# A change to a kernel

A Trainium2 kernel in raw Bass. Each change is traced through the code before it is run; then its result is given, and at the end why.

## The inputs

From the reference program:

~~~python
kernel_name = 'mk_adaln_ffn_d1_seqx_r4_c89a0a'
_drawn_inputs = setup_inputs
def setup_inputs(seed: int=0):
    np.random.seed(seed)
    _w = jnp.asarray
    def _rec_inputs():
        import jax
        import jax.numpy as jnp
        _rk = jax.random.key(seed)
        x = 7.22e-05 + 1 * jax.random.normal(jax.random.fold_in(_rk, 1), (16, 256, 512), jnp.float32)
        _lenS = 256 - jax.random.randint(jax.random.fold_in(_rk, 7), (16,), 0, max(1, 256 // 4) + 1, jnp.int32)
        _lenS2 = 256 - jax.random.randint(jax.random.fold_in(_rk, 8), (16,), 0, max(1, 256 // 4) + 1, jnp.int32)
        cond_2048 = jax.random.bernoulli(jax.random.fold_in(_rk, 11), 0.5063, (16, 512)).astype(jnp.float32)
        return (x, cond_2048)
    x, cond_2048 = _rec_inputs()
    def _L0_cond_setup():
        import jax, jax.numpy as jnp
        import numpy as np
        NH = 8
        NEG = -1e+30
        key = jax.random.key(seed)
        k1, k2, k3, k4 = jax.random.split(key, 4)
        B, D, T = (4, 256, 512)
        x = jax.random.normal(k1, (B, D, T), dtype=jnp.float32)
        mask = jax.random.randint(k2, (B, T), 0, 2).astype(jnp.float32)
        lim = float(np.sqrt(6.0 / (D + D)))
        Wq = jax.random.uniform(k3, (D, D), dtype=jnp.float32, minval=-lim, maxval=lim)
        Wo = jax.random.uniform(k4, (D, D), dtype=jnp.float32, minval=-lim, maxval=lim)
        return {'x': x, 'mask': mask, 'Wq': Wq, 'Wo': Wo}
    _L0_cond_all = _L0_cond_setup()
    _L0_cond_in = {k: v for k, v in _L0_cond_all.items() if k in ('Wq', 'Wo')}
    del _L0_cond_all
    def _L0_ffn_setup():
        import jax, jax.numpy as jnp
        import numpy as np
        B, S, D, I, E, K = (4, 256, 512, 256, 8, 2)
        key = jax.random.key(seed)
        ks = jax.random.split(key, 7)
        def w(k, shape, fan_in):
            return jax.random.normal(k, shape, dtype=jnp.float32) * fan_in ** (-0.5)
        return {'hidden_states': jax.random.normal(ks[0], (B, S, D), dtype=jnp.float32), 'router_w': w(ks[1], (D, E), D), 'gate_up_w': w(ks[2], (E, D, 2 * I), D), 'down_w': w(ks[3], (E, I, D), I), 'shared_gate_w': w(ks[4], (D, I), D), 'shared_up_w': w(ks[5], (D, I), D), 'shared_down_w': w(ks[6], (I, D), I)}
    _L0_ffn_all = _L0_ffn_setup()
    _L0_ffn_in = {k: v for k, v in _L0_ffn_all.items() if k in ('router_w', 'gate_up_w', 'down_w', 'shared_gate_w', 'shared_up_w', 'shared_down_w')}
    del _L0_ffn_all
    return {'x': x, 'cond_2048': cond_2048, 'L0_cond_Wq': _L0_cond_in['Wq'], 'L0_cond_Wo': _L0_cond_in['Wo'], 'L0_ffn_router_w': _L0_ffn_in['router_w'], 'L0_ffn_gate_up_w': _L0_ffn_in['gate_up_w'], 'L0_ffn_down_w': _L0_ffn_in['down_w'], 'L0_ffn_shared_gate_w': _L0_ffn_in['shared_gate_w'], 'L0_ffn_shared_up_w': _L0_ffn_in['shared_up_w'], 'L0_ffn_shared_down_w': _L0_ffn_in['shared_down_w']}
def setup_inputs(seed=0):
    import zlib
    import numpy as np
    out = dict(_drawn_inputs(seed))
    spreads = {}
    factors = {}
    for name, (base, spread) in spreads.items():
        noise = np.random.default_rng([zlib.crc32(name.encode()), seed]).standard_normal(out[name].shape)
        drawn = base * np.exp(spread * noise) if base else spread * noise
        out[name] = jnp.asarray(drawn.astype(out[name].dtype))
    for name, factor in factors.items():
        out[name] = (out[name] * factor).astype(out[name].dtype)
    return out
~~~

## The kernel

This version passes the check below. Parts that the changes do not touch are left out, as marked.

~~~python
from contextlib import ExitStack
import numpy as np
import concourse.bass as bass
from concourse import mybir
ALU = mybir.AluOpType
ACT = mybir.ActivationFunctionType
AX = mybir.AxisListType
F32 = mybir.dt.float32
F32R = mybir.dt.float32r
I32 = mybir.dt.int32
P = 128
BANK = 512
DK = 32
# ... lines 14 to 22 stand in the diff
BANK_OF = dict([(m[0], m[-1]) for m in MISC + MISC_SETUP + MISC_TAIL])
def misc_list(kind):
    return [m for m in MISC
            if not (kind == FIRST and m[0].startswith("prev"))
            and not (kind == PENULT and m[0] == "proj0")
            and not (kind == LAST and m[0] in ("proj0", "proj1", "v0", "max0"))]
def in_bank(uses, name):
    return [m[0] for m in uses if m[-1] == BANK_OF[name]]
def misc_count(b, kind, name):
    before = len(in_bank(MISC_SETUP, name))
    if kind != FIRST:
        middles = b - 2 if kind == LAST else b - 1
        before = before + len(in_bank(misc_list(FIRST), name)) + len(in_bank(misc_list(MIDDLE), name)) * middles
    if kind == LAST:
        before = before + len(in_bank(misc_list(PENULT), name))
    return before + in_bank(misc_list(kind), name).index(name)
def setup_count(name):
    return in_bank(MISC_SETUP, name).index(name)
# ... lines 41 to 44 left out
def build(nc, x, cond, wq, wo, router_w, gate_up_w, down_w, sh_gate_w, sh_up_w, sh_down_w, out):
    B, D, T = x.shape
    E, _, F2 = gate_up_w.shape
    I = F2 // 2
    KD = D // P
    KT = T // P
    NQ = T // P
    G = D // P
    TOKENS = B * D
    TT = TOKENS // P
# ... lines 55 to 57 left out
    with ctx:
        def sb(name, shape, dt=F32):
            return ctx.enter_context(nc.sbuf_tensor(name, shape, dt))
        def sem(name):
            return ctx.enter_context(nc.semaphore(name))
        bank = [ctx.enter_context(nc.psum_tensor(f"bank{i}", [P, BANK], F32)) for i in range(8)]
# ... lines 64 to 68 left out
        shared_loaded = sem("shared_loaded")
        attention = ExitStack()
        ctx.enter_context(attention)
        def sb(name, shape, dt=F32):
            return attention.enter_context(nc.sbuf_tensor(name, shape, dt))
        HPU = 4
        NJ = HPU * NQ
# ... lines 76 to 78 left out
        R_MASK, R_MAX = 3 * DK, 3 * DK + 1
        K_LOGIT, K_ALL = 3 * DK, R_MAX + 2
        STACK_LOADS, MASK_LOADS, MAX_LOADS, SPLIT_STORES = 16 * 6, 16 * 2, 16 * 2, 16 * 2
        ADDS = 6
        logit_bank, key_bank, ctx_bank, misc = bank[0:2], bank[2:4], bank[4:6], bank[6:8]
        w_nat = sb("w_nat", [P, 2, KD, D])
# ... lines 85 to 94 stand in the diff
        qm = sb("qm", [P, T])
        q_hi = [sb(f"q_hi{g}", [P, T], F32R) for g in range(G)]
        q_lo = [sb(f"q_lo{g}", [P, T], F32R) for g in range(G)]
        q_stack = [[sb(f"q_stack{par}_{g}", [P, HPU, T], F32R) for g in range(G)] for par in range(2)]
        k_stack = [[sb(f"k_stack{par}_{g}", [P, HPU, T], F32R) for g in range(G)] for par in range(2)]
# ... lines 100 to 104 left out
        probsT = sb("probsT", [P, NJ, T])
        key_sum = [sb(f"key_sum{g}", [P, HPU, T]) for g in range(G)]
        sums_turned = sb("sums_turned", [P, T // DK, DK])
        inv_sum = sb("inv_sum", [P, T // DK])
        inv_wide = sb("inv_wide", [P, T])
# ... lines 110 to 122 stand in the diff
        max_loaded = [[sem(f"max_loaded{par}_{g}") for g in range(G)] for par in range(2)]
        ident_cleared = sem("ident_cleared")
        ident_ready = sem("ident_ready")
        ones_ready = sem("ones_ready")
        written = [sem(f"misc_written{i}") for i in range(2)]
        emptied = [sem(f"misc_emptied{i}") for i in range(2)]
        qm_ready = sem("qm_ready")
        hi_ready = sem("hi_ready")
        lo_ready = sem("lo_ready")
        logits_written = sem("logits_written")
        logits_reduced = sem("logits_reduced")
        max_hi_ready = sem("max_hi_ready")
        keys_written = sem("keys_written")
        probs_ready = sem("probs_ready")
        weighed = sem("weighed")
        added = sem("added")
        inv_chain = sem("inv_chain")
        normalised = sem("normalised")
        hidden_stored = sem("hidden_stored")
        pool_waits_passed = sem("pool_waits_passed")
        sp_waits_passed = sem("sp_waits_passed")
# ... lines 144 to 152 left out
        def is_int(n, m):
            return isinstance(n, int) and n == m
        def exists(kind, g, du):
            return not (kind == PENULT and g + du > 3) and not (kind == LAST and g + du > 1)
        def place(b, par, g, du):
            db, gg = divmod(g + du, G)
            return b + db, (par + db) % 2, gg
        def nth(b, par, each):
            return (b - par) // 2 * each + each if isinstance(b, int) else each // 2 * b + (each - each // 2 * par)
        def tail(name):
# ... lines 163 to 179 stand in the diff
                    b2, par2, _ = place(b, par, g, -2)
                    sp.wait_ge(stack_loaded[par2][g], nth(b2, par2, STACK_LOADS))
                    passed()
                ready, src, dst = ((hi_ready, q_hi, hi_dram), (lo_ready, q_lo, lo_dram))[part]
                sp.wait_ge(ready, u + 1)
                passed()
                sp.dma_start(dst[g, :, :, :].rearrange("h d t -> (h d) t"), src[g][:, :].bitcast(F32))\
                    .then_inc(split_stored, 16)
            def load_stacks(b, par, g):
                u = 2 * b + g
                if not (isinstance(u, int) and u < 4):
                    sp.wait_ge(keys_written, NJ * (u - 3))
# ... lines 192 to 202 stand in the diff
                                 mask_dram[i, bass.ds(b, 1), :].unsqueeze(1).broadcast_to([1, HPU, T]))\
                        .then_inc(mask_row_loaded[par][g], 16)
            def load_max(par, g, name, count):
                sp.wait_ge(emptied[BANK_OF[name]], count + 1)
                passed()
                for i, part in enumerate((max_hi, max_lo)):
                    dst = q_stack[par][g][R_MAX + i:R_MAX + i + 1, :, :]
# ... lines 210 to 236 stand in the diff
            load_mask_row(0, 0, 1)
            store_split(1, 1, 0, 0)
            store_split(1, 1, 0, 1)
            load_max(0, 0, "first_max0", setup_count("first_max0"))
            for dst, src in zip(shared_in, (sh_gate_w, sh_up_w)):
                sp.dma_start(dst[:, :, :], src.rearrange("(k p) i -> p k i", p=P)).then_inc(shared_loaded, 16)
# ... lines 243 to 263 stand in the diff
            def passed():
                pool.sem_inc(pool_waits_passed, 1)
            nc.gpsimd.memset(ident[:, :], 0.0).then_inc(ident_cleared, 1)
            pool.wait_ge(ident_cleared, 1)
            nc.gpsimd.affine_select(out=ident[:, :], in_=ident[:, :], compare_op=ALU.not_equal, fill=1.0,
                                    base=0, pattern=[[-1, P]], channel_multiplier=1).then_inc(ident_ready, 1)
            pool.wait_ge(mask_loaded, 16)
            nc.gpsimd.tensor_scalar(mask_k[:, :], mask_rows[:, :], MASK_NEG, -MASK_NEG, ALU.mult, ALU.add)\
                .then_inc(mask_split, 1)
            def lower(b, g):
# ... lines 274 to 280 stand in the diff
                    .then_inc(lo_ready, 1)
            def add_probs(b, g, k, pair):
                u = 2 * b + g
                pool.wait_ge(probs_ready, NJ * u + HPU * k + 2 * pair + 2)
# ... lines 285 to 288 left out
                if k == 1:
                    if not (isinstance(u, int) and u < 2):
                        pool.wait_ge(normalised, u - 1)
# ... lines 292 to 295 left out
                    passed()
                    nc.gpsimd.tensor_tensor(total, total, probs(k), ALU.add).then_inc(added, 1)
            for u in range(3):
                lower(*divmod(u, G))
# ... lines 300 to 306 stand in the diff
                            add_probs(b, g, k, pair)
            rows(pool, body)
        @block.tensor
# ... lines 310 to 374 stand in the diff
                        j = (route, [done("prev_hidT0"), done("prev_hidT1")])
                    elif name.startswith("prev_hidT"):
# ... lines 377 to 387 stand in the diff
                nc.tensor.matmul(logit_bank[i % 2][:, :], q_stack[par][g][0:K_LOGIT, h, q * P:(q + 1) * P],
                                 k_stack[par][g][0:K_LOGIT, h, :], start=True, stop=True).then_inc(logits_written, 1)
            def find_keys(b, par, g, j):
                n = NJ * (2 * b + g) + j
                k, h = divmod(j, HPU)
                if j == 0:
                    pe.wait_ge(mask_row_loaded[par][g], nth(b, par, MASK_LOADS))
                    pe.wait_ge(max_loaded[par][g], nth(b, par, MAX_LOADS))
                if not (isinstance(n, int) and n < 2):
                    pe.wait_ge(probs_ready, n - 1)
                nc.tensor.matmul(key_bank[j % 2][:, :], k_stack[par][g][0:K_ALL, h, k * P:(k + 1) * P],
                                 q_stack[par][g][0:K_ALL, h, :], start=True, stop=True).then_inc(keys_written, 1)
            def weigh(b, g, k):
                u = 2 * b + g
                pe.wait_ge(probs_ready, NJ * u + HPU * (k + 1))
                if k == 0 and not (isinstance(u, int) and u < 2):
                    pe.wait_ge(normalised, u - 1)
                for h in range(HPU):
                    last = nc.tensor.matmul(ctx_bank[g][h * DK:(h + 1) * DK, :], vals[g][:, k, h, :],
                                            probsT[:, HPU * k + h, :], start=(k == 0), stop=(k == NQ - 1))
                last.then_inc(weighed, 1)
# ... lines 409 to 419 stand in the diff
            pe.wait_ge(ones_ready, 5)
            for i in range(LEAD):
                find_logits(0, 0, 1, i)
            pe.wait_ge(router_loaded, 16)
            def body(b, kind, par):
                for s in range(2 * NJ):
                    g, j = divmod(s, NJ)
                    du, i = divmod(j + LEAD, NJ)
# ... lines 428 to 434 stand in the diff
                        elif g == 1:
                            weigh(b, 0, NQ - 1)
                        elif kind != FIRST:
                            weigh(b - 1, 1, NQ - 1)
# ... lines 439 to 447 left out
        def _(act):
            def empty(name, count, dst, view=lambda m: m[:, :]):
                i = BANK_OF[name]
                act.wait_ge(written[i], count + 1)
                nc.scalar.activation(dst, view(misc[i]), ACT.Copy).then_inc(emptied[i], 1)
            def upper(b, g, name, count):
# ... lines 454 to 460 stand in the diff
                i = BANK_OF[name]
                act.wait_ge(written[i], count + 1)
                if not is_int(2 * b + g, 0):
                    b1, par1, g1 = place(b, par, g, -1)
                    act.wait_ge(max_loaded[par1][g1], nth(b1, par1, MAX_LOADS))
                nc.scalar.activation(max_hi[:, :], misc[i][0:NJ, 0:P], ACT.Copy, scale=-1.0).then_inc(max_hi_ready, 1)
            def empty_values(b, g, name, count):
                u = 2 * b + g
                if not (isinstance(u, int) and u < 2):
                    act.wait_ge(weighed, NQ * (u - 1))
                empty(name, count, vals[g][:, :, :, :], lambda m: m[:, :].rearrange("p (k h d) -> p k h d", k=NQ, h=HPU))
            def exp(b, g, j):
                u = 2 * b + g
                k, h = divmod(j, HPU)
                act.wait_ge(keys_written, NJ * u + j + 1)
                if not is_int(u, 0):
                    if h == 0:
                        act.wait_ge(weighed, NQ * (u - 1) + k + 1)
                    if h % 2 == 0:
                        act.wait_ge(added, ADDS * (u - 1) + 2 * max(k - 1, 0) + h // 2 + 1)
# ... lines 481 to 487 stand in the diff
                        upper(b + 1, 1, name, c)
                    elif name == "proj0":
                        upper(b + 2, 0, name, c)
                    elif name == "v1":
# ... lines 492 to 503 left out
            def weights(name, dst):
                empty(name, setup_count(name), dst, lambda m: m[:, :].rearrange("p (k c) -> p k c", k=KD))
            weights("wqT", wqT[:, :, :])
            upper(0, 0, "p0", setup_count("p0"))
# ... lines 508 to 513 stand in the diff
                for s in range(2 * NJ):
                    g, j = divmod(s, NJ)
                    exp(b, g, j)
                    empty_misc(b, kind, par, s)
            rows(act, body)
            act.wait_ge(hidden_stored, 16 * B)
# ... lines 520 to 524 left out
        def _(dve):
# ... lines 526 to 529 left out
                    .then_inc(logits_reduced, 1)
            def lower_max(b, g, name, count):
                i = BANK_OF[name]
                dve.wait_ge(max_hi_ready, 2 * b + g + 1)
# ... lines 534 to 547 stand in the diff
                nc.vector.transpose(sums_turned[:, :, :].rearrange("p c r -> p (c r)"), misc[i][:, :])\
                    .then_inc(emptied[i], 1)
            def invert(name, count, u):
                dve.wait_ge(emptied[BANK_OF[name]], count + 1)
                nc.vector.reciprocal(inv_sum[:, :], sums_turned[:, :, 0]).then_inc(inv_chain, 1)
                dve.wait_ge(inv_chain, 2 * u + 1)
                nc.vector.transpose(inv_wide[:, :], inv_sum[:, :].unsqueeze(2).broadcast_to([P, T // DK, DK]))\
                    .then_inc(inv_chain, 1)
            def normalise(b, g):
                u = 2 * b + g
# ... lines 558 to 585 stand in the diff
                                          misc[i][:, 0:KD * E].rearrange("p (k e) -> p k e", k=KD)).then_inc(emptied[i], 1)
            nc.vector.memset(ones_col[:, :], 1.0).then_inc(ones_ready, 1)
# ... lines 588 to 596 stand in the diff
            for i in range(LEAD):
                reduce(0, 1, i)
            def body(b, kind, par):
                for s in range(2 * NJ):
                    g, j = divmod(s, NJ)
                    du, i = divmod(j + LEAD, NJ)
# ... lines 603 to 609 stand in the diff
            dve.wait_ge(written[BANK_OF["prev_hid1"]], misc_count(B - 1, LAST, "prev_hid1") + 1)
            normalise(B - 1, 1)
            i = BANK_OF["tail_router"]
            dve.wait_ge(written[i], tail("tail_router") + 1)
            nc.vector.tensor_copy(logits_all[:, (B - 1) * KD:B * KD, :],
                                  misc[i][:, 0:KD * E].rearrange("p (k e) -> p k e", k=KD)).then_inc(emptied[i], 1)
        attention.close()
        NT = -(-(2 * TOKENS + E * (P - 1)) // (2 * P)) * 2
        KI = I // P
        def sb(name, shape, dt=F32):
            return ctx.enter_context(nc.sbuf_tensor(name, shape, dt))
        gate_up_sb = sb("gate_up_sb", [P, E * KT, F2])
        down_sb = sb("down_sb", [P, E * KI, T])
        experts_loaded = sem("experts_loaded")
        shared_in_hi, shared_in_lo = ([sb(f"shared_in_{part}{i}", [P, KT, I], F32R) for i in range(2)]
                                      for part in ("hi", "lo"))
        shared_out_hi, shared_out_lo = (sb(f"shared_out_{part}", [P, KI, T], F32R) for part in ("hi", "lo"))
# ... lines 627 to 635 left out
        with routing:
            def rb(name, shape, dt=F32):
                return routing.enter_context(nc.sbuf_tensor(name, shape, dt))
            GROUP = 8
# ... lines 640 to 658 left out
            slots = rb("slots", [P, TT, E])
# ... lines 660 to 693 left out
            def _(sp):
# ... lines 695 to 700 left out
            def _(pool):
# ... lines 702 to 717 left out
                for q in range(2 * TT // GROUP):
# ... lines 719 to 721 left out
                    for k, what in (0, token_no[:, t:t + GROUP]), (2, prob_lo[:, c, t:t + GROUP]):
                        last = nc.gpsimd.tensor_tensor(at_tile[q % 2][:, :, k, :], tile_hot[q % 2][:, :, :],
                                                       what.unsqueeze(2).broadcast_to(wide), ALU.mult)
                    last.then_inc(pool_parts_ready, 1)
            @block2.scalar
            def _(act):
                act.wait_ge(shared_loaded, 48)
                for hi, _, w in shared_parts:
                    nc.scalar.activation(hi[:, :, :], w[:, :, :], ACT.Copy).then_inc(shared_hi_ready, 1)
# ... lines 731 to 733 left out
            def _(pe):
# ... lines 735 to 738 left out
                nc.tensor.matmul(bank[1][:, 0:TT * E], ones[:, :], flat, start=True, stop=True).then_inc(counted, 1)
                for q in range(2 * TT // GROUP):
                    pe.wait_ge(tiles_ready, q + 1)
                    pe.wait_ge(pool_parts_ready, q + 1)
                    for k in range(GROUP):
                        n = q * GROUP + k
                        last = nc.tensor.matmul(bank[2][:, 0:3 * NT], at_place[q % 2][:, k, :],
# ... lines 746 to 749 left out
            def _(dve):
# ... lines 751 to 758 left out
                src = logits_all
                for c in range(2):
# ... lines 761 to 768 left out
                    if c == 0:
                        link(v.scalar_tensor_tensor(out=rest[:, :, :], in0=chosen[0][:, :, :], scalar=LOWEST,
                                                    in1=logits_all[:, :, :], op0=ALU.mult, op1=ALU.add))
                        src = rest
# ... lines 773 to 779 left out
                src, step, i = totals, 1, 0
                while step < TT:
                    v.tensor_copy(cum[i][:, 0:step, :], src[:, 0:step, :])
                    link(v.tensor_tensor(cum[i][:, step:TT, :], src[:, step:TT, :], src[:, 0:TT - step, :], ALU.add))
                    src, step, i = cum[i], 2 * step, 1 - i
# ... lines 785 to 814 left out
                for q in range(2 * TT // GROUP):
# ... lines 816 to 825 left out
                    hi = prob_hi[:, c, t:t + GROUP].bitcast(F32).unsqueeze(2).broadcast_to(wide)
# ... lines 827 to 839 left out
        with experts:
# ... lines 841 to 878 left out
            def exists(n):
                return not isinstance(n, int) or 0 <= n < NT
            @block3.gpsimd
            def _(pool):
# ... lines 883 to 896 left out
            def _(dve):
# ... lines 898 to 926 left out
            def _(act):
# ... lines 928 to 953 left out
            def _(sp):
# ... lines 955 to 966 left out
            def _(pe):
# ... lines 968 to 970 left out
                def turn_in(n, i):
# ... lines 972 to 974 left out
                    for k in range(KT):
                        last = nc.tensor.transpose(inT_bank[i][:, k * P:(k + 1) * P],
                                                   rows_scaled[i][:, k * P:(k + 1) * P], ident[:, :])
                    last.then_inc(in_turned, 1)
                def gate_up(n, i, e):
# ... lines 980 to 982 left out
                    for k in range(KT):
# ... lines 984 to 986 left out
                        last = nc.tensor.matmul(gu_bank[i][:, :], rows_T[i][:, k, :], w,
                                                start=(k == 0), stop=(k == KT - 1))
                    last.then_inc(gu_done, 1)
                def turn_h(n, i):
# ... lines 991 to 993 left out
                    for k in range(KI):
                        last = nc.tensor.transpose(hT_bank[i][:, k * P:(k + 1) * P],
                                                   act_h[i][:, k * P:(k + 1) * P], ident[:, :])
                    last.then_inc(h_turned, 1)
                def down(n, i, e):
# ... lines 999 to 1001 left out
                    for k in range(KI):
                        w = down_sb[:, bass.ds(e * KI + k, 1), :].rearrange("p o f -> p (o f)")
                        last = nc.tensor.matmul(out_bank[i][:, :], act_hT[i][:, k, :], w,
# ... lines 1005 to 1019 left out
        with shared:
# ... lines 1021 to 1066 left out
            def _(sp):
# ... lines 1068 to 1072 left out
                def load_x(b, i):
                    if not first_rows(b):
                        sp.wait_ge(x_added, 2 * (b - 1))
                        sp.sem_inc(sp_waits_passed, 1)
                    sp.dma_start(x_in[i][:, :, :], x[bass.ds(b, 1)].rearrange("o (k p) t -> p (o k) t", p=P))\
                        .then_inc(x_in_loaded[i], 16)
# ... lines 1079 to 1095 left out
            def _(act):
# ... lines 1097 to 1125 left out
            def _(pe):
                def products(dst, pairs):
                    for n, (a, b) in enumerate(pairs):
                        last = nc.tensor.matmul(dst, a, b, start=(n == 0), stop=(n == len(pairs) - 1))
                    return last
                def turn_tokens(b, i):
                    pe.wait_ge(tok_loaded[i], 8 * (b - i) + 16)
                    for h in range(2):
                        if not first_rows(b, 1):
                            pe.wait_ge(tokT_lo_ready, 2 * b - 1 + h)
                        for k in range(2):
                            for m in range(KD):
                                c = k * D + m * P
                                last = nc.tensor.transpose(bank[h][:, c:c + P],
                                                           tok[i][:, m, (2 * h + k) * P:(2 * h + k + 1) * P], ident[:, :])
                        last.then_inc(tok_turned, 1)
                def gate_up(b, i):
# ... lines 1143 to 1145 left out
                    for hi, lo, dst in zip(shared_in_hi, shared_in_lo, (gate_bank[i], up_bank[i])):
                        for m in range(KI):
                            last = products(dst[:, m * D:(m + 1) * D],
# ... lines 1149 to 1170 left out
            def _(pool):
# ... lines 1172 to 1189 left out
            def _(dve):
                def lower_tokens(b, i):
                    for h in range(2):
# ... lines 1193 to 1195 left out
                        part = tokT_hi[i][:, 2 * h:2 * h + 2, :]
# ... lines 1197 to 1212 left out
                def add_up(b, i):
                    for h in range(KD):
                        rows = [expert_row[c][i][h] for c in range(2)]
                        dve.wait_ge(row_gathered[i][h], 16 * (b - i) + 32)
                        nc.vector.tensor_tensor(rows[0][:, :], rows[0][:, :], rows[1][:, :],
                                                ALU.add).then_inc(row_sum_ready, 1)
                    dve.wait_ge(x_in_loaded[i], 8 * (b - i) + 16)
                    for h in range(KD):
                        rows = [expert_row[c][i][h] for c in range(2)]
                        dve.wait_ge(row_sum_ready, 2 * b + h + 1)
                        nc.vector.tensor_tensor(rows[0][:, :], rows[0][:, :], x_in[i][:, h, :], ALU.add)\
                            .then_inc(x_added, 1)
                    for h in range(KD):
                        rows = [expert_row[c][i][h] for c in range(2)]
                        n = 2 * b + h
                        dve.wait_ge(x_added, n + 1)
                        dve.wait_ge(shared_done, n + 1)
                        if not first_rows(b, 1):
                            dve.wait_ge(out_stored[h], 16 * b)
                        nc.vector.tensor_tensor(total[h][:, :], sum_bank[h][:, :], rows[0][:, :], ALU.add)\
                            .then_inc(total_ready, 1)
# ... lines 1234 to 1246 left out
def kernel(**inputs):
# ... lines 1248 to 1251 left out
    arrays, args = {}, []
    for name in _INS:
        a = np.ascontiguousarray(inputs[name])
        arrays[f"in_{name}"] = a
        args.append(nc.dram_tensor(f"in_{name}", a.shape, mybir.dt.from_np(a.dtype), kind="ExternalInput").ap())
    shape = inputs["x"].shape
    args.append(nc.dram_tensor("out_0", shape, F32, kind="ExternalOutput").ap())
# ... lines 1259 to 1261 left out
~~~

## The check

Each version is built for the chip and then run in the instruction-level simulator with its race detector on. The run must end, and the outputs must be finite and agree with the reference within bounds. A version can fail by a data race, a semaphore race, a deadlock, NaN or inf, wrong values, a read of memory that it has not written, or a refusal by the build. The simulator fills memory that was never written with NaN and refuses most reads of bytes that still belong to an earlier tile. The race detector takes semaphore waits and drains, with what follows from them, as order. Queue order serves between TensorE's matmuls and transposes, except in the row-tile case below; on another engine it does not order a compute instruction's write after an earlier compute instruction's read, whatever the distance. It also counts as data races, when nothing orders them, two engines on one PSUM bank and 32-partition quadrant, reads included; two matmuls from different row tiles of one tiling mode into one bank and quadrant; and two Pool instructions in which different Q7 cores both read or both write the same 16 partitions, the cores being counted from each operand's start partition. A wait on an engine's compute instruction covers its earlier compute instructions. Most reads of SBUF or PSUM bytes last written under another tensor's name are refused, padding included.

## Change 1, to the kernel above

~~~diff
--- before.py
+++ after.py
@@ -14,9 +14,12 @@
 NEG = -1e30
 LOWEST = -3.0e38
 FIRST, MIDDLE, PENULT, LAST = range(4)
-MISC = [("v1", 7, 0), ("prev_sums1", 9, 1), ("proj1", 10, 0), ("max1", 11, 1), ("prev_hid0", 14, 0),
-        ("prev_hid1", 16, 1), ("prev_hidT0", 19, 0), ("prev_hidT1", 21, 1), ("v0", 23, 0), ("sums0", 25, 1),
-        ("proj0", 26, 0), ("max0", 27, 1), ("prev_router", 30, 0)]
+MISC = [("v1", (2, 3), 0), ("proj1", (4, 7), 1), ("prev_sums1", (9,), 0), ("prev_hid0", (10, 14), 1),
+        ("max1", (11,), 0),
+        ("prev_hid1", (16, 18), 0), ("proj0", (19, 20), 1), ("prev_hidT0", (22,), 0), ("v0", (23, 24), 1),
+        ("sums0", (25,), 0), ("prev_hidT1", (26,), 1), ("max0", (27,), 0), ("prev_router", (28, 30, 31), 0)]
+MASKED_AT = {"proj1": 8, "proj0": 21}
+EMPTIED_AT = {"proj1": 8, "proj0": 22}
 MISC_SETUP = [("wqT", 0), ("p0", 1), ("p1", 0), ("first_v0", 1), ("woT", 0), ("p2", 1), ("first_max0", 0)]
 MISC_TAIL = [("tail_sums1", 1), ("tail_hid0", 0), ("tail_hid1", 1), ("tail_hidT0", 0), ("tail_hidT1", 1),
              ("tail_router", 0)]
@@ -85,10 +88,10 @@
         wqT = sb("wqT", [P, KD, D])
         woT = sb("woT", [P, KD, D])
         router_sb = sb("router_sb", [P, KT, E])
-        x_row = sb("x_row", [P, KD, T])
+        x_row = [sb(f"x_row{par}", [P, KD, T]) for par in range(2)]
         mask_rows = sb("mask_rows", [B, T])
         mask_k = sb("mask_k", [B, T])
-        mask_wide = sb("mask_wide", [P, T])
+        mask_wide = [sb(f"mask_wide{par}", [P, T]) for par in range(2)]
         mask_dram = nc.dram_tensor("mask_dram", [2, B, T], F32)
         hi_dram, lo_dram = (nc.dram_tensor(f"{part}_dram", [G, HPU, DK, T], F32) for part in ("hi", "lo"))
         qt = [sb(f"qt{g}", [P, T]) for g in range(G)]
@@ -110,13 +113,14 @@
         ctxn = sb("ctxn", [P, G, T])
         hid = sb("hid", [P, KD, T])
         hidT = sb("hidT", [P, KD, KT, P])
-        x_loaded = sem("x_loaded")
+        x_loaded = [sem(f"x_loaded{par}") for par in range(2)]
         weights_loaded = [sem(f"weights_loaded{i}") for i in range(2)]
         router_loaded = sem("router_loaded")
         mask_loaded = sem("mask_loaded")
         mask_split = sem("mask_split")
         mask_stored = sem("mask_stored")
-        wide_loaded = sem("wide_loaded")
+        wide_loaded = [sem(f"wide_loaded{par}") for par in range(2)]
+        head_loaded = [sem(f"head_loaded{h}") for h in range(HPU)]
         split_stored = sem("split_stored")
         stack_loaded = [[sem(f"stack_loaded{par}_{g}") for g in range(G)] for par in range(2)]
         mask_row_loaded = [[sem(f"mask_row_loaded{par}_{g}") for g in range(G)] for par in range(2)]
@@ -163,17 +167,32 @@
             return tail_count(B, name)
         def four(m):
             return m[:, :].rearrange("p (k c) -> p k c", c=P)
+        def fill_stacks(eng, par, g):
+            hi, lo = (part[g, :, :, :].rearrange("h d t -> d h t") for part in (hi_dram, lo_dram))
+            for stack, parts in ((k_stack[par][g], (hi, hi, lo)), (q_stack[par][g], (hi, lo, hi))):
+                for r, part in enumerate(parts):
+                    eng.dma_start(stack[r * DK:(r + 1) * DK, :, :].bitcast(F32), part)\
+                        .then_inc(stack_loaded[par][g], 16)
         @block.sync
         def _(sp):
             def passed():
                 sp.sem_inc(sp_waits_passed, 1)
-            def load_x(b):
-                if not is_int(b, 0):
-                    sp.wait_ge(qm_ready, 2 * b)
+            def load_x(b, par):
+                if not (isinstance(b, int) and b < 2):
+                    sp.wait_ge(qm_ready, 2 * b - 2)
                     passed()
-                sp.dma_start(x_row[:, :, :], x[bass.ds(b, 1)].rearrange("o (k p) t -> p (o k) t", p=P))\
-                    .then_inc(x_loaded, 16)
-                sp.dma_start(mask_wide[:, :], cond[bass.ds(b, 1), :].broadcast_to([P, T])).then_inc(wide_loaded, 16)
+                sp.dma_start(x_row[par][:, :, :], x[bass.ds(b, 1)].rearrange("o (k p) t -> p (o k) t", p=P))\
+                    .then_inc(x_loaded[par], 16)
+                sp.dma_start(mask_wide[par][:, :], cond[bass.ds(b, 1), :].broadcast_to([P, T]))\
+                    .then_inc(wide_loaded[par], 16)
+            def load_heads(g):
+                sp.wait_ge(lo_ready, 1)
+                for h in range(HPU):
+                    for stack, parts in ((k_stack[0][g], (q_hi[g], q_hi[g], q_lo[g])),
+                                         (q_stack[0][g], (q_hi[g], q_lo[g], q_hi[g]))):
+                        for r, part in enumerate(parts):
+                            sp.dma_start(stack[r * DK:(r + 1) * DK, h, :].bitcast(F32),
+                                         part[h * DK:(h + 1) * DK, :].bitcast(F32)).then_inc(head_loaded[h], 16)
             def store_split(b, par, g, part):
                 u = 2 * b + g
                 if part == 0 and not (isinstance(u, int) and u < 2):
@@ -192,11 +211,7 @@
                     passed()
                 sp.wait_ge(split_stored, SPLIT_STORES * (u + 1))
                 passed()
-                hi, lo = hi_dram[g, :, :, :].rearrange("h d t -> d h t"), lo_dram[g, :, :, :].rearrange("h d t -> d h t")
-                for stack, parts in ((k_stack[par][g], (hi, hi, lo)), (q_stack[par][g], (hi, lo, hi))):
-                    for r, part in enumerate(parts):
-                        sp.dma_start(stack[r * DK:(r + 1) * DK, :, :].bitcast(F32), part)\
-                            .then_inc(stack_loaded[par][g], 16)
+                fill_stacks(sp, par, g)
             def load_mask_row(b, par, g):
                 for i, stack in enumerate((q_stack[par][g], k_stack[par][g])):
                     sp.dma_start(stack[R_MASK:R_MASK + 1, :, :].bitcast(F32),
@@ -210,27 +225,24 @@
                     sp.dma_start(dst.bitcast(F32).rearrange("o h (q p) -> o (h q) p", p=P), part[:, :].bitcast(F32))\
                         .then_inc(max_loaded[par][g], 16)
             def store_hidden(b, copied):
-                for i in range(2):
-                    sp.wait_ge(emptied[i], copied[i])
+                for name, count in copied:
+                    sp.wait_ge(emptied[BANK_OF[name]], count + 1)
                     passed()
                 sp.dma_start(hidden[bass.ds(b * D, D), :].rearrange("(k p) t -> p k t", p=P), hid[:, :, :])\
                     .then_inc(hidden_stored, 16)
             sp.sem_inc(hidden_stored, 16)
+            sp.sem_inc(split_stored, SPLIT_STORES)
+            sp.sem_inc(stack_loaded[0][0], STACK_LOADS)
             sp.dma_start(w_nat[:, 0, :, :], wq.rearrange("(m p) d -> p m d", p=P)).then_inc(weights_loaded[0], 16)
-            load_x(0)
+            load_x(0, 0)
             sp.dma_start(mask_rows[:, :], cond).then_inc(mask_loaded, 16)
+            load_x(1, 1)
             sp.dma_start(w_nat[:, 1, :, :], wo.rearrange("(m p) d -> p m d", p=P)).then_inc(weights_loaded[1], 16)
             sp.dma_start(router_sb[:, :, :], router_w.rearrange("(k p) e -> p k e", p=P)).then_inc(router_loaded, 16)
-            store_split(0, 0, 0, 0)
-            store_split(0, 0, 0, 1)
-            load_stacks(0, 0, 0)
-            load_x(1)
-            store_split(0, 0, 1, 0)
-            store_split(0, 0, 1, 1)
-            load_stacks(0, 0, 1)
             sp.wait_ge(mask_split, 1)
             for i, part in enumerate((mask_rows, mask_k)):
                 sp.dma_start(mask_dram[i, :, :], part[:, :]).then_inc(mask_stored, 16)
+            load_heads(0)
             sp.wait_ge(ones_ready, 5)
             sp.wait_ge(mask_stored, 32)
             load_mask_row(0, 0, 0)
@@ -243,21 +255,22 @@
             sp.dma_start(shared_out[:, :, :], sh_down_w.rearrange("(k p) d -> p k d", p=P)).then_inc(shared_loaded, 16)
             def body(b, kind, par):
                 for g in range(G):
-                    if g == 1 and exists(kind, 1, 3):
-                        load_x(b + 2)
+                    if g == 0 and exists(kind, 1, 3):
+                        load_x(b + 2, par)
                     if exists(kind, g, 2):
                         load_stacks(*place(b, par, g, 2))
                         load_mask_row(*place(b, par, g, 2))
                     if g == 1 and kind != FIRST:
-                        store_hidden(b - 1, [misc_count(b, kind, f"prev_hid{i}") + 1 for i in range(2)])
+                        store_hidden(b - 1, [(name, misc_count(b, kind, name)) for name in ("prev_hid0", "prev_hid1")])
+                    if exists(kind, g, 3):
+                        store_split(*place(b, par, g, 3), 0)
                     if exists(kind, g, 1):
                         name = f"max{1 - g}"
                         load_max(*place(b, par, g, 1)[1:], name, misc_count(b, kind, name))
                     if exists(kind, g, 3):
-                        store_split(*place(b, par, g, 3), 0)
                         store_split(*place(b, par, g, 3), 1)
             rows(sp, body)
-            store_hidden(B - 1, [tail(f"tail_hid{i}") + 1 for i in range(2)])
+            store_hidden(B - 1, [(name, tail(name)) for name in ("tail_hid0", "tail_hid1")])
             sp.wait_ge(hidden_stored, 16 * B + 16)
         @block.gpsimd
         def _(pool):
@@ -274,7 +287,10 @@
                 u = 2 * b + g
                 pool.wait_ge(hi_ready, u + 1)
                 passed()
-                if not (isinstance(u, int) and u < 2):
+                if is_int(u, 2):
+                    for loaded in head_loaded:
+                        pool.wait_ge(loaded, STACK_LOADS)
+                elif not (isinstance(u, int) and u < 2):
                     pool.wait_ge(split_stored, SPLIT_STORES * (u - 1))
                     passed()
                 nc.gpsimd.tensor_tensor(q_lo[g][:, :], qm[:, :], q_hi[g][:, :].bitcast(F32), ALU.subtract)\
@@ -300,7 +316,7 @@
             def body(b, kind, par):
                 for g in range(G):
                     for k in range(1, NQ):
-                        if k == NQ - 1 and exists(kind, g, 3):
+                        if k == 2 and exists(kind, g, 3):
                             b3, _, g3 = place(b, par, g, 3)
                             lower(b3, g3)
                         for pair in range(2):
@@ -310,65 +326,75 @@
         def _(pe):
             def turn(dst, src, n=P):
                 return nc.tensor.transpose(dst, src, ident[0:n, 0:n])
-            def turn_blocks(dst, src, n):
-                for k in range(n):
+            def turn_blocks(dst, src, ks):
+                for k in ks:
                     last = turn(dst[:, k * P:(k + 1) * P], src(k))
                 return last
-            def turn_weights(m, i):
+            def share(n, part, parts):
+                return range(part * n // parts, (part + 1) * n // parts)
+            def turn_weights(m, part, parts, i):
                 pe.wait_ge(weights_loaded[i], 16)
                 for k in range(KD):
                     for j in range(KD):
                         c = k * D + j * P
                         last = turn(m[:, c:c + P], w_nat[:, i, j, k * P:(k + 1) * P])
                 return last
-            def project_q(m, b, g):
-                pe.wait_ge(x_loaded, 16 * (b + 1))
-                for k in range(KD):
-                    last = nc.tensor.matmul(m[:, :], wqT[:, k, g * P:(g + 1) * P], x_row[:, k, :],
+            def project_q(m, part, parts, b, par, g):
+                if part == 0:
+                    pe.wait_ge(x_loaded[par], nth(b, par, 16))
+                for k in share(KD, part, parts):
+                    last = nc.tensor.matmul(m[:, :], wqT[:, k, g * P:(g + 1) * P], x_row[par][:, k, :],
                                             start=(k == 0), stop=(k == KD - 1))
                 return last
-            def turn_values(m, b, g):
-                pe.wait_ge(hi_ready, 2 * b + g + 1)
-                return turn_blocks(m, lambda k: qt[g][:, k * P:(k + 1) * P], NQ)
-            def turn_max(m, b, g):
+            def turn_values(m, part, parts, b, g):
+                if part == 0:
+                    pe.wait_ge(hi_ready, 2 * b + g + 1)
+                return turn_blocks(m, lambda k: qt[g][:, k * P:(k + 1) * P], share(NQ, part, parts))
+            def turn_max(m, part, parts, b, g):
                 pe.wait_ge(logits_reduced, NJ * (2 * b + g + 1))
                 return turn(m[0:NJ, 0:P], row_max[g][:, :])
-            def add_up(m, b, g):
+            def add_up(m, part, parts, b, g):
                 pe.wait_ge(added, ADDS * (2 * b + g + 1))
                 for h in range(HPU):
                     last = nc.tensor.matmul(m[h * DK:(h + 1) * DK, :], ones_col[:, :], key_sum[g][:, h, :],
                                             start=True, stop=True)
                 return last
-            def hidden_half(m, b, e):
-                pe.wait_ge(normalised, 2 * b + 2)
-                for g in range(G):
+            def hidden_half(m, part, parts, b, e):
+                for g in share(G, part, parts):
+                    pe.wait_ge(normalised, 2 * b + g + 1)
                     last = nc.tensor.matmul(m[:, :], woT[:, g, e * P:(e + 1) * P], ctxn[:, g, :],
                                             start=(g == 0), stop=(g == G - 1))
                 return last
-            def turn_hidden(m, e, copied):
-                pe.wait_ge(emptied[BANK_OF[f"prev_hid{e}"]], copied)
-                return turn_blocks(m, lambda k: hid[:, e, k * P:(k + 1) * P], KT)
-            def route(m, copied):
-                for e in range(KD):
-                    pe.wait_ge(emptied[BANK_OF[f"prev_hidT{e}"]], copied[e])
-                    for k in range(KT):
-                        last = nc.tensor.matmul(m[:, e * E:(e + 1) * E], hidT[:, e, k, :], router_sb[:, k, :],
-                                                start=(k == 0), stop=(k == KT - 1))
+            def turn_hidden(m, part, parts, e, copied):
+                if part == 0:
+                    pe.wait_ge(emptied[BANK_OF[f"prev_hid{e}"]], copied)
+                return turn_blocks(m, lambda k: hid[:, e, k * P:(k + 1) * P], share(KT, part, parts))
+            def route(m, part, parts, copied):
+                for n in share(KD * KT, part, parts):
+                    e, k = divmod(n, KT)
+                    if k == 0:
+                        pe.wait_ge(emptied[BANK_OF[f"prev_hidT{e}"]], copied[e])
+                    last = nc.tensor.matmul(m[:, e * E:(e + 1) * E], hidT[:, e, k, :], router_sb[:, k, :],
+                                            start=(k == 0), stop=(k == KT - 1))
                 return last
+            def use_part(name, count, part, parts, f, *args):
+                i = BANK_OF[name]
+                if part == 0 and not is_int(count, 0):
+                    pe.wait_ge(emptied[i], count)
+                last = f(misc[i], part, parts, *args)
+                if part == parts - 1:
+                    last.then_inc(written[i], 1)
             def use(name, count, f, *args):
-                i = BANK_OF[name]
-                if not is_int(count, 0):
-                    pe.wait_ge(emptied[i], count)
-                f(misc[i], *args).then_inc(written[i], 1)
-            def use_misc(b, kind, slot):
+                use_part(name, count, 0, 1, f, *args)
+            def use_misc(b, kind, par, slot):
                 done = lambda n: misc_count(b, kind, n) + 1
-                for name, s, _ in misc_list(kind):
-                    if s != slot:
+                for name, slots, _ in misc_list(kind):
+                    if slot not in slots:
                         continue
                     job = {
                         "v1": (turn_values, b, 1), "v0": (turn_values, b + 1, 0),
                         "prev_sums1": (add_up, b - 1, 1), "sums0": (add_up, b, 0),
-                        "proj1": (project_q, b + 1, 1), "proj0": (project_q, b + 2, 0),
+                        "proj1": (project_q, b + 1, 1 - par, 1), "proj0": (project_q, b + 2, par, 0),
                         "max1": (turn_max, b, 1), "max0": (turn_max, b + 1, 0),
                         "prev_hid0": (hidden_half, b - 1, 0), "prev_hid1": (hidden_half, b - 1, 1)}
                     if name == "prev_router":
@@ -377,11 +403,14 @@
                         j = (turn_hidden, int(name[-1]), done(f"prev_hid{name[-1]}"))
                     else:
                         j = job[name]
-                    use(name, misc_count(b, kind, name), *j)
+                    use_part(name, misc_count(b, kind, name), slots.index(slot), len(slots), *j)
             def find_logits(b, par, g, i):
                 n = NJ * (2 * b + g) + i
                 h, q = divmod(i, NQ)
-                if i == 0:
+                if isinstance(n, int) and n < NJ:
+                    if q == 0:
+                        pe.wait_ge(head_loaded[h], STACK_LOADS)
+                elif i == 0:
                     pe.wait_ge(stack_loaded[par][g], nth(b, par, STACK_LOADS))
                 if not (isinstance(n, int) and n < 2):
                     pe.wait_ge(logits_reduced, n - 1)
@@ -409,11 +438,11 @@
             pe.wait_ge(ident_ready, 1)
             use("wqT", setup_count("wqT"), turn_weights, 0)
             pe.wait_ge(emptied[BANK_OF["wqT"]], setup_count("wqT") + 1)
-            use("p0", setup_count("p0"), project_q, 0, 0)
-            use("p1", setup_count("p1"), project_q, 0, 1)
+            use("p0", setup_count("p0"), project_q, 0, 0, 0)
+            use("p1", setup_count("p1"), project_q, 0, 0, 1)
             use("first_v0", setup_count("first_v0"), turn_values, 0, 0)
             use("woT", setup_count("woT"), turn_weights, 1)
-            use("p2", setup_count("p2"), project_q, 1, 0)
+            use("p2", setup_count("p2"), project_q, 1, 1, 0)
             for i in range(NJ):
                 find_logits(0, 0, 0, i)
             use("first_max0", setup_count("first_max0"), turn_max, 0, 0)
@@ -428,7 +457,7 @@
                     if exists(kind, g, du + 1):
                         find_logits(*place(b, par, g, du + 1), i)
                     find_keys(b, par, g, j)
-                    use_misc(b, kind, s)
+                    use_misc(b, kind, par, s)
                     if j % HPU == 1:
                         if j > HPU:
                             weigh(b, g, j // HPU - 1)
@@ -454,7 +483,10 @@
                 u = 2 * b + g
                 act.wait_ge(qm_ready, u + 1)
                 empty(name, count, qt[g][:, :])
-                if not (isinstance(u, int) and u < 2):
+                if is_int(u, 2):
+                    for loaded in head_loaded:
+                        act.wait_ge(loaded, STACK_LOADS)
+                elif not (isinstance(u, int) and u < 2):
                     act.wait_ge(split_stored, SPLIT_STORES * (u - 1))
                 nc.scalar.activation(q_hi[g][:, :], qm[:, :], ACT.Copy).then_inc(hi_ready, 1)
             def upper_max(b, par, g, name, count):
@@ -481,7 +513,7 @@
                 nc.scalar.activation(probsT[:, j, :], key_bank[j % 2][:, :], ACT.Exp, scale=SCALE).then_inc(probs_ready, 1)
             def empty_misc(b, kind, par, slot):
                 for name, s, _ in misc_list(kind):
-                    if s + (2 if name.startswith("proj") else 0) != slot:
+                    if EMPTIED_AT.get(name, s[-1]) != slot:
                         continue
                     c = misc_count(b, kind, name)
                     if name == "proj1":
@@ -508,6 +540,11 @@
             upper(0, 1, "p1", setup_count("p1"))
             empty_values(0, 0, "first_v0", setup_count("first_v0"))
             weights("woT", woT[:, :, :])
+            for ready, src, dst in ((hi_ready, q_hi[1], hi_dram), (lo_ready, q_lo[1], lo_dram)):
+                act.wait_ge(ready, 2)
+                act.dma_start(dst[1, :, :, :].rearrange("h d t -> (h d) t"), src[:, :].bitcast(F32)).then_inc(split_stored, 16)
+            act.wait_ge(split_stored, 2 * SPLIT_STORES)
+            fill_stacks(act, 0, 1)
             upper(1, 0, "p2", setup_count("p2"))
             upper_max(0, 0, 0, "first_max0", setup_count("first_max0"))
             def body(b, kind, par):
@@ -534,14 +571,14 @@
                 nc.vector.scalar_tensor_tensor(out=max_lo[:, :], in0=misc[i][0:NJ, 0:P], scalar=-1.0,
                                                in1=max_hi[:, :].bitcast(F32), op0=ALU.mult, op1=ALU.subtract)\
                     .then_inc(emptied[i], 1)
-            def mask_q(b, g, name, count):
+            def mask_q(b, par, g, name, count):
                 u = 2 * b + g
                 i = BANK_OF[name]
-                dve.wait_ge(wide_loaded, 16 * (b + 1))
+                dve.wait_ge(wide_loaded[par], nth(b, par, 16))
                 if not is_int(u, 0):
                     dve.wait_ge(lo_ready, u)
                 dve.wait_ge(written[i], count + 1)
-                nc.vector.tensor_tensor(qm[:, :], misc[i][:, :], mask_wide[:, :], ALU.mult).then_inc(qm_ready, 1)
+                nc.vector.tensor_tensor(qm[:, :], misc[i][:, :], mask_wide[par][:, :], ALU.mult).then_inc(qm_ready, 1)
             def turn_sums(name, count):
                 i = BANK_OF[name]
                 dve.wait_ge(written[i], count + 1)
@@ -558,28 +595,28 @@
                 dve.wait_ge(inv_chain, 2 * u + 2)
                 dve.wait_ge(weighed, NQ * (u + 1))
                 nc.vector.tensor_tensor(ctxn[:, g, :], ctx_bank[g][:, :], inv_wide[:, :], ALU.mult).then_inc(normalised, 1)
-            def do_misc(b, kind, slot):
+            def do_misc(b, kind, par, slot):
                 g, j = divmod(slot, NJ)
                 names = [m[0] for m in misc_list(kind)]
                 proj, maxi = f"proj{1 - g}", f"max{1 - g}"
                 sums, bs, gs = ("prev_sums1", b - 1, 1) if g == 0 else ("sums0", b, 0)
+                if proj in names and slot == MASKED_AT[proj]:
+                    b3, par3, g3 = place(b, par, g, 3)
+                    mask_q(b3, par3, g3, proj, misc_count(b, kind, proj))
                 if sums in names:
                     c = misc_count(b, kind, sums)
                     if j == 9:
                         turn_sums(sums, c)
                     if j == 10:
                         invert(sums, c, 2 * bs + gs)
-                if j == 10 and proj in names:
-                    b3, _, g3 = place(b, 0, g, 3)
-                    mask_q(b3, g3, proj, misc_count(b, kind, proj))
                 if j == 11 and maxi in names:
                     b1, _, g1 = place(b, 0, g, 1)
                     lower_max(b1, g1, maxi, misc_count(b, kind, maxi))
-                if j == 11 and sums in names:
+                if j == 12 and sums in names:
                     if g == 1 and kind != FIRST:
                         dve.wait_ge(written[BANK_OF["prev_hid1"]], misc_count(b, kind, "prev_hid1") + 1)
                     normalise(bs, gs)
-                if slot == 30 and kind != FIRST:
+                if slot == 31 and kind != FIRST:
                     i, c = BANK_OF["prev_router"], misc_count(b, kind, "prev_router")
                     dve.wait_ge(written[i], c + 1)
                     nc.vector.tensor_copy(logits_all[:, bass.ds((b - 1) * KD, KD), :],
@@ -588,9 +625,9 @@
             for stacks in k_stack:
                 for stack in stacks:
                     nc.vector.memset(stack[R_MASK:P, :, :].bitcast(F32), 1.0).then_inc(ones_ready, 1)
-            mask_q(0, 0, "p0", setup_count("p0"))
-            mask_q(0, 1, "p1", setup_count("p1"))
-            mask_q(1, 0, "p2", setup_count("p2"))
+            mask_q(0, 0, 0, "p0", setup_count("p0"))
+            mask_q(0, 0, 1, "p1", setup_count("p1"))
+            mask_q(1, 1, 0, "p2", setup_count("p2"))
             for i in range(NJ):
                 reduce(0, 0, i)
             lower_max(0, 0, "first_max0", setup_count("first_max0"))
@@ -603,7 +640,7 @@
                     if exists(kind, g, du + 1):
                         bb, _, gg = place(b, par, g, du + 1)
                         reduce(bb, gg, i)
-                    do_misc(b, kind, s)
+                    do_misc(b, kind, par, s)
             rows(dve, body)
             turn_sums("tail_sums1", tail("tail_sums1"))
             invert("tail_sums1", tail("tail_sums1"), UNITS - 1)
~~~

### Trace

**Step 1, the hunks in order.**
- `MISC`: uses get slot tuples, new order, new banks; `MASKED_AT` and `EMPTIED_AT` added.
- `x_row`, `mask_wide`, `x_loaded`, `wide_loaded` become pairs by parity; `head_loaded[0..3]` added.
- `fill_stacks` factored out; `load_x(b, par)`; new `load_heads`, copying q_hi/q_lo into stacks SBUF to SBUF.
- `store_hidden` waits by name; `sem_inc` on `split_stored` (32) and `stack_loaded[0][0]` (96); SP setup and body reordered.
- Pool `lower`: unit 2 waits on `head_loaded`; called at k == 2.
- PE: jobs split into parts (`share`, `use_part`); `find_logits` waits on `head_loaded` for unit 0.
- ACT: `upper` unit 2 waits on `head_loaded`; empties at `EMPTIED_AT`; ACT stores and fills unit 1.
- DVE: `mask_q` at slots 8 and 21, `normalise` at j == 12, router copy at 31.

**Step 2, setup stacks.** KD=2, KT=4, NQ=4, HPU=4, NJ=16, B=16. Does `head_loaded[h]` reach its wait? Two stacks times three parts times 16 is 96 = `STACK_LOADS`. Source rows `h * DK:(h + 1) * DK` go to `stack[r * DK..., h, :]`, the same map as "h d t -> d h t". `lo_ready` ≥ 1 implies `hi_ready` ≥ 1, since `lower` waited for it. The overwrite of q_hi[0] and q_lo[0] by unit 2 waits on all four heads in `upper` and `lower`. Closed.

**Step 3, split_stored.** SP adds 32 for unit 0, ACT's two stores add 32, and ACT waits for 64. Could unit 2's stores meet that wait early? They need `hi_ready` ≥ 3, which `upper(1, 0, "p2")` raises after ACT's wait in ACT's own program. They cannot. The wait of `store_split(1, 1, 0, 0)` on `stack_loaded[0][0]` ≥ 96 is met by the `sem_inc`; nothing reads hi_dram[0] for unit 0, so no hazard is hidden. Later, `load_stacks(u+2)` waits for 32*(u+3) before unit u+3 is stored.

**Step 4, setup deadlock.** ACT needs `lo_ready` ≥ 2: Pool runs lower(0) and lower(1) without needing unit 2. `upper(1, 0)` needs `head_loaded`, whose DMAs SP issues after `mask_split` and `lo_ready` ≥ 1. SP's next `hi_ready` ≥ 3 follows that. There is no cycle.

**Step 5, x_row parity.** `load_x(b + 2, par)` waits `qm_ready` ≥ 2b+2, so both of batch b's projections and mask products are done. proj0 waits `nth(b+2, par, 16)`: at b=0 this is 32, the second load of parity 0. proj1 uses batch b+1 at 1-par. These are right. Growth is 6 KiB; the printed attention tensors come to roughly 166 KiB, so space is not close.

**Step 6, bank chain.** Bank 0: v1 2-3, prev_sums1 9, max1 11, prev_hid1 16-18, hidT0 22, sums0 25, max0 27, router 28-31. Bank 1: proj1 4-7, prev_hid0 10-14, proj0 19-20, v0 23-24, hidT1 26. List order equals slot order in each bank, and part 0 of each use waits `emptied[i]` ≥ count, so uses are serial. Split accumulations (proj1 k=0 at 4, k=1 at 7) have no other matmul in their bank between the parts. In the router, e=1's start clears bits over the bank, as the Trainium skill's PSUM page says, but e=0 is finished then (n=0..3 before n=4).

**Step 7, does any empty come too late?** proj1: written at PE 7, masked at DVE 8, emptied at ACT 8, wanted at PE 10. `mask_q` for unit 2b+3 needs `lo_ready` ≥ 2b+3, raised for unit 2b+2 in the previous trip. prev_hid0's second part at 14 needs `normalised` ≥ 2b, from DVE 12. proj0: PE 20, DVE 21, ACT 22, wanted by v0 at 23. v0 at ACT 24, hidT1 at 26, max0 at DVE 27, router at 28. Each emptier sits at a slot no later than the PE slot that needs it, and PE's `find_keys` at that slot precedes its misc use. Pool's lower(2b+3) waits for the upper of slot 8 and needs only exps of slots up to 7. No deadlock is seen.

**Step 8, who owns qt[0] when v0 reads it?** v0's job is `(turn_values, b + 1, 0)`, which transposes `qt[g][:, k * P:(k + 1) * P]` with g=0: unit 2b+2's projection. proj0's job is `(project_q, b + 2, par, 0)`, and ACT's `upper(b + 2, 0, name, c)` executes `empty(name, count, qt[g][:, :])`, storing unit 2b+4 in the same qt[0]. `qt` holds one buffer per g and the change does not double it.

Formerly v0 stood at slot 23 and proj0 at 26, emptied at 28: read, then overwrite. Now proj0 is emptied at `EMPTIED_AT["proj0"]` = 22 and v0 runs at 23 and 24.

First trip, b=0: setup's "p2" puts unit 2 (batch 1) in qt[0]. At ACT slot 22, upper(2, 0) replaces it with unit 4 (batch 2). v0 at PE slot 23 should turn unit 2. Can it run earlier? Both uses are in bank 1 and v0 follows proj0, so `pe.wait_ge(emptied[i], count)` demands proj0's emptying, which is that very ACT copy. `hi_ready` ≥ 3 holds already and protects nothing. So vals[0] for batch 1 receives batch 2's values, on every schedule.

Middle trip b=6: batch 7 gets batch 8's values. b=13: v0 should read unit 28 and finds unit 30. At PENULT, b=14, proj0 is dropped and v0 reads unit 30 properly. Batches 1 to 14 are wrong in group 0.

**Step 9, is that a race rather than wrong data?** The ACT write precedes the PE read through `emptied[1]`, and the next write to qt[0] follows ACT's emptying of v0, which waited for `written`. All accesses are ordered and initialised; the data is finite but from another batch.

**Step 10, the twin.** v1 (2, 3) reads qt[1] of unit 2b+1; proj1 empties unit 2b+3 into it at ACT 8, after ACT emptied v1 at 3. That order is sound, so only g=0 is affected.

**Step 11, remaining buffers.** ctxn[0] is rewritten at slot 28 after DVE waits for prev_hid1's `written`, now raised at PE 18. hidT's next writers follow the router through the bank-0 chain and PE's program order for matmul completion. vals[0] is emptied at 24, after weigh(b, 0, 3) at slot 17. Lines 492 to 503 of ACT's emptying are left out.

**Step 12, weighing.** No race, cycle or illegal operand was found in the printed lines. The certain fault is proj0 moved ahead of v0 over the single qt[0]. Wrong attention values for half the heads of fourteen batches change the hidden rows, the routing and the FFN outputs well beyond rounding. The forecast is a completed run with finite, wrong outputs.

Verdict before the run: it gives wrong values (chance of passing: 3 in 100).

### Result

The version deadlocked.

~~~text
DeadlockException: Deadlock detected!
simulate(): machine quiescent with 16 timeline(s) still parked — deadlock:
  Core 0: PE waits for ACT, ACT waits for PE.
  The program has branches, so an instruction said to be still to come may never run.
  Core 0: PE is stuck at I-2895 (Matmult, kernel.py:328): misc_emptied1 (Sem134) is 79 and must be >= 128. ACT I-3980 (Activation, kernel.py:481) would add 1, but comes 1 instruction after I-3978, where ACT is stuck.
  Core 0: ACT is stuck at I-3978 (Activation, kernel.py:481): misc_written0 (Sem131) is 128 and must be >= 129. PE I-2898 (Matmult, kernel.py:328) would add 1, but comes 3 instructions aft
~~~

## Trying a fix

The message shows the tail. Bank 0 has 127 uses before `tail_hid0`, so `turn_hidden` for e=0 asks for 128; bank 1 has 77, then `tail_sums1` and `tail_hid1`, hence 79. `MISC` moved `prev_hid0` to bank 1 while `tail_hid0` stayed in bank 0, and `turn_hidden` takes the bank from `prev_hid{e}`. PE therefore waits on `emptied[1]`, and ACT on `written[0]` >= 129, which is `tail_hidT0`, PE's own next write. For e=1 the slip runs the other way: `emptied[0]` >= 79 is long true and orders nothing. Name, count and bank must agree; exchanging the two banks in `MISC_TAIL` mends both. Behind it stands step 8's separate fault: `proj0` replaces `qt[0]` before `v0` reads it. `v0` must precede `proj0`, as `v1` precedes `proj1`.

~~~diff
--- before.py
+++ after.py
@@ -17,10 +17,10 @@
 MISC = [("v1", (2, 3), 0), ("proj1", (4, 7), 1), ("prev_sums1", (9,), 0), ("prev_hid0", (10, 14), 1),
         ("max1", (11,), 0),
-        ("prev_hid1", (16, 18), 0), ("proj0", (19, 20), 1), ("prev_hidT0", (22,), 0), ("v0", (23, 24), 1),
+        ("prev_hid1", (16, 18), 0), ("v0", (19, 20), 1), ("proj0", (21, 23), 1), ("prev_hidT0", (22,), 0),
         ("sums0", (25,), 0), ("prev_hidT1", (26,), 1), ("max0", (27,), 0), ("prev_router", (28, 30, 31), 0)]
-MASKED_AT = {"proj1": 8, "proj0": 21}
-EMPTIED_AT = {"proj1": 8, "proj0": 22}
+MASKED_AT = {"proj1": 8, "proj0": 24}
+EMPTIED_AT = {"proj1": 8, "proj0": 25}
 MISC_SETUP = [("wqT", 0), ("p0", 1), ("p1", 0), ("first_v0", 1), ("woT", 0), ("p2", 1), ("first_max0", 0)]
-MISC_TAIL = [("tail_sums1", 1), ("tail_hid0", 0), ("tail_hid1", 1), ("tail_hidT0", 0), ("tail_hidT1", 1),
+MISC_TAIL = [("tail_sums1", 1), ("tail_hid0", 1), ("tail_hid1", 0), ("tail_hidT0", 0), ("tail_hidT1", 1),
              ("tail_router", 0)]
 BANK_OF = dict([(m[0], m[-1]) for m in MISC + MISC_SETUP + MISC_TAIL])
~~~

The tail waits now name the banks that hold `tail_hid0` and `tail_hid1`, with thresholds 79 and 128. In the rows, `v0` is emptied at 20, after the weighing at 17, and `proj0` runs at 21 and 23, is masked at 24 and emptied at 25, before `prev_hidT1` at 26. Pool's `lower` waits longer, but slot 25 needs none of its later adds. The risk is a left-out tail line or `tail_count` that assumes the former banks, or a third fault still hidden. Chance of passing: 82 in 100.

The patched version passed the check.

The pass confirms both repairs together; no run separated them, and the patched version was not run on a chip. It cures the fault: tail waits ask the bank counted, and `v0` reads `qt[0]` before `proj0` replaces it. `proj0` gives up its early place, ending at 23 instead of 20. "`v0` must precede `proj0`" is too strong: a second `qt[0]` would also do. The tail's calls are left out, so their arguments were inferred.

## Why change 1 failed

The deciding rule is the code's own: a count must be awaited on the semaphore it counts. It comes from `turn_hidden`, which picks the semaphore by `prev_hid{e}` and is handed the count. In the first kernel the loop's and the tail's names had the same banks, which protected the wait.

By the code, only the emptying of `tail_hidT1` could still raise `misc_emptied1`, to 80, and ACT is stuck before it, so a chip would hang as well (not run).

The trace in hindsight. No step visited `MISC_TAIL`. Step 6 listed only the loop's uses of each bank, and step 7 closed with "No deadlock is seen" after following loop slots alone; step 12 repeated that no cycle was found and wrongly forecast a completed run. No step asked whether a wait phrased through `BANK_OF` of one name still fits a count taken from another. The printed `pe.wait_ge(emptied[BANK_OF[f"prev_hid{e}"]], copied)` beside the unchanged `("tail_hid0", 0)` showed the mismatch.

The fault of steps 8 and 9 is real by the code, but no run reached a comparison with it: the deadlock comes first.

To carry over. When a change reassigns banks in a table, look up every wait that takes its semaphore from one entry's name and its count from another's, the tail after the loop included, and compute both numbers there.
